# A change to a kernel

A Trainium2 kernel in raw Bass. Each change is traced through the code before it is run; then its result is given, and at the end why.

## The inputs

From the reference program:

~~~python
kernel_name = 'mk_adj_preln_d4_adj_r2_645b92'
~~~

The reference program's inputs, by name, type and shape:

~~~text
x: float32 [64, 128, 128]
adj: float32 [64, 128, 128]
L0_gnn_pool_p: float32 [128]
L0_gnn_W_ih: float32 [384, 128]
L0_gnn_W_hh: float32 [384, 128]
L0_gnn_b_ih: float32 [384]
L0_gnn_b_hh: float32 [384]
L0_gnn_W0: float32 [1, 128, 128]
L1_gnn_W_ioux: float32 [256, 128]
L1_gnn_b_ioux: float32 [256]
L1_gnn_W_iouh: float32 [256, 128]
L1_gnn_b_iouh: float32 [256]
L1_gnn_W_coux: float32 [128, 128]
L1_gnn_b_coux: float32 [128]
L1_gnn_W_couh: float32 [128, 128]
L1_gnn_b_couh: float32 [128]
L2_gnn_eps: float32 [1]
L2_gnn_W1: float32 [128, 256]
L2_gnn_b1: float32 [256]
L2_gnn_W2: float32 [256, 128]
L2_gnn_b2: float32 [128]
L3_gnn_W_rel: float32 [128, 128]
L3_gnn_b_rel: float32 [128]
L3_gnn_W_root: float32 [128, 128]
L3_gnn_ln_gamma: float32 [128]
L3_gnn_ln_beta: float32 [128]
~~~

## The kernel

This version passes the check below. Parts that the changes do not touch are left out, as marked.

~~~python
from contextlib import ExitStack
import concourse.bass as bass
from concourse import mybir
F32 = mybir.dt.float32
BF16 = mybir.dt.bfloat16
ALU = mybir.AluOpType
ACT = mybir.ActivationFunctionType
AX_X = mybir.AxisListType.X
P = 128
# ... lines 10 to 16 stand in the diff
        return
    eng.wait_ge(sem, count)
def pipeline(eng, total, steps):
    last = max(lag for lag, _ in steps)
    def one(s, su, q):
        for lag, step in steps:
            if q is None:
                t = s - lag
                if 0 <= t < total:
                    step(t, t // UN, t % UN)
            else:
                step(q * UN + (su - lag), q + (su - lag) // UN, (su - lag) % UN)
    for s in range(PRO):
        one(s, 0, None)
    with eng.Fori(PRO // UN, total // UN) as q:
        for su in range(UN):
# ... lines 33 to 38 stand in the diff
    return tile[:, bass.ds(t, 1), :].rearrange("p a d -> p (a d)")
def rows(tensor, t):
    if isinstance(t, int):
        return tensor[t, :, :]
    return tensor[bass.ds(t, 1), :, :].rearrange("a n m -> n (a m)")
def part(tile, t, c):
    if isinstance(t, int):
        return tile[:, t, c, :]
    return tile[:, bass.ds(t, 1), c, :].rearrange("p a d -> p (a d)")
def graph_layers(nc, d, out):
    x, adj = d["x"], d["adj"]
    T, N, D = x.shape
# ... lines 51 to 54 left out
    an_scr = nc.dram_tensor("an_scr", (T, N, N), F32, kind="Internal").ap()
    x1_scr = nc.dram_tensor("x1_scr", (T, N, D), F32, kind="Internal").ap()
    h_scr = nc.dram_tensor("h_scr", (T, N, D), F32, kind="Internal").ap()
    with ExitStack() as ctx:
        def sb(name, shape):
            return ctx.enter_context(nc.sbuf_tensor(name, shape, F32))
        def sem(name):
            return ctx.enter_context(nc.semaphore(name))
        banks = [ctx.enter_context(nc.psum_tensor(f"bank{i}", [P, 512], F32)) for i in range(8)]
        ident = sb("ident", [P, P])
# ... lines 65 to 72 stand in the diff
        w2 = sb("w2", [P, 2, P])
        wrr = sb("wrr", [P, 2, P])
        p_bc = sb("p_bc", [P, P])
# ... lines 76 to 78 left out
        bcol = sb("bcol", [P, 16])
        bias = sb("bias", [P, 8])
# ... lines 81 to 86 stand in the diff
        hb_f = sb("hb_f", [P, T, 3 * D // 2])
        adjb = adjb_f[:, :, :].bitcast(BF16).rearrange("p t (c n) -> p t c n", c=3)
        hb = hb_f[:, :, :].bitcast(BF16).rearrange("p t (c n) -> p t c n", c=3)
        x_res = hb_f[:, :, 0:D]
        h_t = sb("h_t", [P, N, T])
# ... lines 92 to 105 stand in the diff
        dsum = sb("dsum", [P, UN, 4])
        cnt = sb("cnt", [P, UN, 4])
# ... lines 108 to 110 left out
        z_s = sb("z_s", [P, P])
# ... lines 112 to 115 left out
        omz_s = sb("omz_s", [P, P])
        m_s = sb("m_s", [P, P])
# ... lines 118 to 125 stand in the diff
        s_xload = [sem("x_head_loaded"), sem("x_rest_loaded")]
        s_wt_ps = sem("w_turned")
# ... lines 128 to 130 left out
        s_rpn = sem("pool_norm_ready")
        s_alone = sem("lone_wait")
        adj_in = [sem(f"adj_in{i}") for i in range(UN)]
        at_out = [sem(f"at_out{i}") for i in range(UN)]
        s_anout = [sem(f"adjn_stored{i}") for i in range(UN)]
        x1_out = [sem(f"x1_stored{i}") for i in range(UN)]
# ... lines 137 to 145 stand in the diff
        xa_ps, xa_sb = sem("xa_product"), sem("xa_copied")
        r_ps, z_ps, n_ps = sem("r_gate_sum"), sem("z_gate_sum"), sem("n_gate_sum")
        r_done, z_done, n_done = sem("r_ready"), sem("z_ready"), sem("n_ready")
        hn_done, pre_done, zo_done, m_done, w_ready, omz_done = (sem("hn_scaled"), sem("n_input_ready"), sem("zw_ready"),
                                                       sem("omz_n_ready"), sem("w_ready"), sem("omz_ready"))
        wt_ps, wn_sb = sem("w_new_turned"), sem("w_new_copied")
        out_ps, x1_done = sem("layer0_product"), sem("x1_ready")
        a1_done, ra_done, a2_done, split_done = (sem("adj_part1"), sem("adj_rest"), sem("adj_part2"),
# ... lines 154 to 160 stand in the diff
        def alone(eng):
            eng.sem_inc(s_alone, 1)
# ... lines 163 to 202 left out
        def slots(width=1):
            first = taken[0]
            taken[0] += UN * width
# ... lines 206 to 216 stand in the diff
        ac_ld = [sem(f"ac_ld{i}") for i in range(UN)]
        o_st = [sem(f"o_st{i}") for i in range(UN)]
        q_x2, q_ae = sem("x2_ready"), sem("adj_eps_ready")
        q_st = [sem(f"q_st{i}") for i in range(3)]
# ... lines 221 to 232 stand in the diff
        NW = 26
        block = ctx.enter_context(nc.Block())
        @block.sync
        def _(sp):
            sp.dma_start(x_res[:, 0:PRO, :], x[0:PRO, :, :].rearrange("t n d -> n t d")).then_inc(s_xload[0], 16)
            loads = [0]
            def w(dst, src):
                sp.dma_start(dst, src).then_inc(s_wload, 16)
                loads[0] += 1
            for i, name in ((W_IH, "L0_gnn_W_ih"), (W_HH, "L0_gnn_W_hh"), (W_IX, "L1_gnn_W_ioux"),
# ... lines 243 to 260 left out
            assert loads[0] == NW - 2, loads
# ... lines 262 to 267 stand in the diff
            def store_at(t, q, u):
                need(sp, at_sb, t + 1)
                dst = rows(at_scr, t)
                sp.dma_start(dst, pa_s[:, u, 1, :]).then_inc(at_out[u], 16)
            def store_adjn(t, q, u):
                need(sp, adjn_done, t + 1)
# ... lines 274 to 282 stand in the diff
            for m in range(NBLK):
                sp.dma_start(coef[:, m, :, :], piece[:, m, :, :]).then_inc(s_coef, 16)
            for g in range(NG):
                for k in range(BLK):
                    src = bass.AP(an_scr.tensor, g * GB * N * N + k * N + BLK,
                                  [[N * N, GB], [BLK * N + BLK, NBLK - 1], [1, BLK]])
                    sp.dma_start(next_r[k * GB:(k + 1) * GB, :, g, :], src).then_inc(s_coef, 16)
            for m in range(NBLK):
                sp.wait_ge(s_hts, m + 1)
                for g in range(NG):
                    dst = bass.AP(h_scr.tensor, g * GB * N * D + m * BLK * D, [[D, BLK], [N * D, GB], [1, D]])
                    sp.dma_start(dst, hnt_s[:, g, :]).then_inc(s_hscr, 16)
                if m < NBLK - 1:
                    sp.wait_ge(s_h3, m + 1)
# ... lines 297 to 299 left out
            def load_ae(t, q, u):
                need(sp, q_ae, t - UN + 1)
                src = rows(at_scr, t)
                sp.dma_start(ae_in[:, u, :], src).then_inc(in_ld[u], 16)
            def load_x(t, q, u):
                need(sp, q_x2, t - UN + 1)
                sp.dma_start(h_in[:, u, :], rows(h_scr, t)).then_inc(in_ld[u], 16)
                sp.dma_start(at(x_res, t), rows(x1_scr, t)).then_inc(in_ld[u], 16)
            def load_ac(t, q, u):
                need(sp, q_cvp, t - UN + 1)
                src = rows(at_scr, t)
                sp.dma_start(ac_in[:, u, :], src).then_inc(ac_ld[u], 16)
            def store_out(t, q, u):
                need(sp, q_o, t + 1)
                dst = rows(out, t)
                sp.dma_start(dst, o_s[:, u, :]).then_inc(o_st[u], 16)
            for u in range(UN):
                sp.wait_ge(at_out[u], 16 * (T // UN))
                sp.wait_ge(x1_out[u], 16 * (T // UN))
# ... lines 319 to 325 stand in the diff
        def _(pool):
            g = nc.gpsimd
            g.memset(mhalf[:, :], -0.5).then_inc(s_const, 1)
            g.memset(epsc[:, :], LN_EPS).then_inc(s_const, 1)
# ... lines 330 to 339 left out
            for k in range(BLK):
                pool.wait_ge(s_const, 8 + k)
# ... lines 342 to 354 stand in the diff
                    need(pool, done, t + 1)
                    if not isinstance(t, int):
                        alone(pool)
# ... lines 358 to 368 stand in the diff
                need(pool, s_xp, m + 1)
                if isinstance(m, int):
                    row = next_r[:, m, :, :]
                else:
                    row = next_r[:, bass.ds(m, 1), :, :].rearrange("p a g i -> p (a g) i")
                    alone(pool)
                for gg in range(NG):
                    last = g.tensor_tensor(bd_s[:, gg, :, :], row[:, gg:gg + 1, :].to_broadcast([P, GB, BLK]),
                                           diag16[:, :].rearrange("p (b a) -> p b a", a=1).to_broadcast([P, GB, BLK]),
                                           ALU.mult)
# ... lines 379 to 386 left out
            def split_states(m):
                need(pool, s_h1, m + 1)
                g.tensor_tensor(hrest[:, :, :], hnt_s[:, :, :], hntb[:, :, 0, :], ALU.subtract).then_inc(s_hr, 1)
                need(pool, s_h2, m + 1)
                g.tensor_tensor(hntb[:, :, 2, :], hrest[:, :, :], hntb[:, :, 1, :], ALU.subtract).then_inc(s_h3, 1)
# ... lines 392 to 396 left out
            def adj_eps(t, q, u):
                need(pool, q_agp, t - UN + 1)
                need(pool, in_ld[u], 48 * (q + 1))
                g.tensor_tensor(ae_s[:, u, :], ae_in[:, u, :], eye_eps[:, :], ALU.add).then_inc(q_ae, 1)
            def x2b(t, q, u):
                need(pool, q_x2, t + 1)
                if not isinstance(t, int):
                    alone(pool)
                g.tensor_tensor(at(x_res, t), x2_s[:, u, :], b2_bc[:, :], ALU.add).then_inc(q_x2b, 1)
            def x3h(t, q, u):
                need(pool, q_h3, t + 1)
                if not isinstance(t, int):
                    alone(pool)
# ... lines 410 to 416 stand in the diff
            a.preload_act_table_set("sigmoid_and_others")
            for c in range(4):
                n = min(4, 13 - 4 * c)
                act.wait_ge(s_wt_ps, c + 1)
                a.activation(w_t[:, 4 * c:4 * c + n, :], banks[c][:, 0:n * P], ACT.Copy).then_inc(s_wt_sb, 1)
            a.activation(bcol[:, :], banks[3][:, P:P + 16], ACT.Copy).then_inc(s_wt_sb, 1)
            act.wait_ge(s_wt_sb, 5)
            a.activation(w_s[:, 0, :], w_t[:, W_0, :], ACT.Copy).then_inc(w_ready, 1)
            act.wait_ge(s_bias, 1)
            act.wait_ge(s_rpn, 1)
            def sig_r(t, q, u):
                need(act, r_ps, t + 1)
                need(act, hn_done, t)
                a.activation(r_s[:, :], bR[:, (u % 2) * P:(u % 2 + 1) * P], ACT.Sigmoid, bias=bias[:, 0:1]).then_inc(r_done, 1)
# ... lines 431 to 439 stand in the diff
                a.activation(n_s[:, :], pre_s[:, :], ACT.Tanh, bias=bcol[:, 2:3]).then_inc(n_done, 1)
            def copy_at(t, q, u):
                need(act, at_out[u], 16 * q)
# ... lines 443 to 452 stand in the diff
                a.activation(th[:, u, :], score[:, u, :], ACT.Tanh, scale=rpn[:, 0:1]).then_inc(th_done, 1)
            def copy_xa(t, q, u):
                need(act, out_ps, t - UN + 1)
                need(act, xa_ps, t + 1)
                a.activation(xa_s[:, u, :], bXA[:, 0:2 * P], ACT.Copy).then_inc(xa_sb, 1)
            def copy_wn(t, q, u):
                need(act, out_ps, t - 1)
# ... lines 460 to 473 stand in the diff
                    alone(act)
                a.activation(part(adjb, t, 0), an_s[:, u, :], ACT.Copy).then_inc(a1_done, 1)
            def split_a2(t, q, u):
                need(act, ra_done, t + 1)
                if not isinstance(t, int):
                    alone(act)
                a.activation(part(adjb, t, 1), ra_s[:, u, :], ACT.Copy).then_inc(a2_done, 1)
            def split_h2(t, q, u):
                need(act, rh_done, t + 1)
                if not isinstance(t, int):
                    alone(act)
                a.activation(part(hb, t, 1), rh_s[:, u, :], ACT.Copy).then_inc(h2_done, 1)
            def copy_ht(t, q, u):
                need(act, wt_ps, min(t + 4, T) if isinstance(t, int) else t + 4)
                need(act, ht_ps, t + 1)
                if isinstance(t, int):
                    dst = h_t[:, :, t:t + 1]
                else:
# ... lines 492 to 500 stand in the diff
                if isinstance(m, int):
# ... lines 502 to 504 left out
                a.activation(ab_s[:, piece * GB:(piece + 1) * GB, :, :].rearrange("p t c i -> p (t c) i"), src,
                             ACT.Copy).then_inc(s_ab, 1)
            act.wait_ge(split_done, T)
            for piece in range(NG):
                next_adj(0, piece)
            def nodes(m, is_last):
                for k in range(BLK):
                    n = m * BLK + k
                    col = slice(k * T, (k + 1) * T)
                    need(act, s_r2p, n + 1)
                    need(act, s_rx, n)
                    a.activation(rg[:, :], bR[:, col], ACT.Sigmoid, bias=bias[:, 2:3]).then_inc(s_r2, 1)
                    need(act, s_z2p, n + 1)
                    need(act, s_hcu, n)
                    a.activation(zg[:, :], bZ[:, col], ACT.Sigmoid, bias=bias[:, 3:4]).then_inc(s_z2, 1)
                    need(act, s_c2p, n + 1)
                    a.activation(hc[:, :], bN[:, col], ACT.Tanh, bias=bias[:, 4:5]).then_inc(s_hc, 1)
                    if k < NG and not is_last:
                        next_adj(m + 1, k)
                    if k == 0 and not (isinstance(m, int) and m == 0):
                        need(act, s_hr, m)
                        a.activation(hntb[:, :, 1, :], hrest[:, :, :], ACT.Copy).then_inc(s_h2, 1)
                need(act, s_hscr, 16 * NG * m)
                need(act, s_htp, m + 1)
                a.activation(hnt_s[:, :, :], bW[:, :], ACT.Copy).then_inc(s_hts, 1)
                if not is_last:
                    need(act, s_hrow, 16 * NG * m)
                    need(act, s_hts, m + 1)
                    a.activation(hntb[:, :, 0, :], hnt_s[:, :, :], ACT.Copy).then_inc(s_h1, 1)
            nodes(0, False)
            with act.Fori(1, NBLK - 1) as m:
                nodes(m, False)
# ... lines 537 to 544 stand in the diff
                a.activation(agg_s[:, u, :], (banks[0], banks[7])[u % 2][:, 0:P], ACT.Copy).then_inc(q_ags, 1)
            def hidden(t, q, u):
# ... lines 547 to 550 left out
                for c in range(2):
                    a.activation(hid_s[:, u // 2, c, :], banks[1][:, 2 * c * P:2 * (c + 1) * P], ACT.Relu,
                                 bias=bcol[:, 12 + c:13 + c]).then_inc(q_his, 1)
# ... lines 554 to 561 stand in the diff
                a.activation(g3_s[:, u, :], banks[3][:, 0:P], ACT.Identity, bias=bcol[:, 15:16],
                             scale=bcol[:, 14:15]).then_inc(q_g3, 1)
            def copy_y1(t, q, u):
# ... lines 565 to 571 stand in the diff
            dve.wait_ge(s_wload, 16 * (NW - 2))
            v.scalar_tensor_tensor(out=junk[:, 0, :], in0=p_bc[:, :], scalar=1.0, in1=p_bc[:, :], op0=ALU.mult,
                                   op1=ALU.mult, accum_out=pn2[:, :]).then_inc(s_setp, 1)
            dve.wait_ge(s_wt_sb, 5)
            v.tensor_tensor(bias[:, 0:2], bcol[:, 0:2], bcol[:, 3:5], ALU.add)
            v.tensor_tensor(bias[:, 2:4], bcol[:, 6:8], bcol[:, 8:10], ALU.add)
            v.tensor_tensor(bias[:, 4:5], bcol[:, 10:11], bcol[:, 11:12], ALU.add)
# ... lines 579 to 586 stand in the diff
                    v.bn_stats(st[:, u, :], src(t, u)).then_inc(st_sem, 1)
                return step
            def aggregate(st, mv, st_sem, mv_sem):
                def step(t, q, u):
                    need(dve, st_sem, t + 1)
                    if not isinstance(t, int):
                        alone(dve)
# ... lines 594 to 607 stand in the diff
                    dve.wait_ge(s_xload[0 if t < PRO else 1], 16)
# ... lines 609 to 626 stand in the diff
                need(dve, sb_ps, t + 1)
                v.tensor_scalar(junk[:, 1, :], bSB[:, 0:P], score[:, u, :], 0.0, ALU.is_gt, ALU.add,
                                accum_out=cnt[:, u, 0:1])
                v.scalar_tensor_tensor(out=junk[:, 2, :], in0=bSB[:, 0:P], scalar=score[:, u, :], in1=below[:, :],
                                       op0=ALU.is_equal, op1=ALU.mult, accum_out=cnt[:, u, 1:2]).then_inc(rk, 1)
            def scale_adj(t, q, u):
                need(dve, s_anout[u], 16 * q)
                need(dve, split_done, t - UN + 1)
                v.tensor_tensor(an_s[:, u, :], adj_s[:, u, :], bSB[:, P:2 * P], ALU.mult).then_inc(adjn_done, 1)
            def rank2(t, q, u):
                need(dve, rk, t * 2 + 1)
                v.tensor_tensor(cnt[:, u, 2:3], cnt[:, u, 0:1], cnt[:, u, 1:2], ALU.add).then_inc(rk, 1)
            def rank3(t, q, u):
# ... lines 640 to 642 left out
                v.tensor_scalar(pa_s[:, u, 0, :], iota[:, :], cnt[:, u, 2:3], th[:, u, :], ALU.is_equal,
                                ALU.mult).then_inc(pick_done, 1)
            def gate_n(t, q, u):
                need(dve, n_ps, t + 1)
                need(dve, r_done, t + 1)
                v.scalar_tensor_tensor(out=hn_s[:, :], in0=bN[:, 2 * P + (u % 2) * P:3 * P + (u % 2) * P],
                                       scalar=bcol[:, 5:6], in1=r_s[:, :],
                                       op0=ALU.add, op1=ALU.mult).then_inc(hn_done, 1)
            def gate_n2(t, q, u):
                need(dve, hn_done, t + 1)
                v.tensor_tensor(pre_s[:, :], hn_s[:, :], bN[:, (u % 2) * P:(u % 2 + 1) * P],
                                ALU.add).then_inc(pre_done, 1)
# ... lines 655 to 660 stand in the diff
                v.tensor_tensor(m_s[:, :], omz_s[:, :], n_s[:, :], ALU.mult).then_inc(m_done, 1)
            def new_w2(t, q, u):
                need(dve, zo_done, t + 1)
                need(dve, wt_ps, t - 1)
                need(dve, m_done, t + 1)
                v.tensor_tensor(w_s[:, (u + 1) % 2, :], m_s[:, :], zw_s[:, :], ALU.add).then_inc(w_ready, 1)
            def x1(t, q, u):
                need(dve, out_ps, t + 1)
                v.tensor_tensor(at(x_res, t), at(x_res, t), bO[:, 0:P], ALU.add).then_inc(x1_done, 1)
            def stats_b(t, q, u):
                need(dve, x1_done, t + 1)
# ... lines 672 to 687 stand in the diff
            def nodes(m, is_last):
                VS = 80
                done = [0]
                def count(ins):
                    done[0] += 1
                    ins.then_inc(s_v, 1)
                    return done[0]
# ... lines 695 to 700 left out
                for k in range(BLK):
# ... lines 702 to 706 left out
                    v.tensor_tensor(rx[:, :], rg[:, :], xp_s[:, k, :], ALU.mult).then_inc(s_rx, 1)
                    need(dve, s_z2, n + 1)
                    c_zx = count(v.tensor_tensor(zx[:, k % 2, :], zg[:, :], xp_s[:, k, :], ALU.mult))
                    v.tensor_scalar(omz2[:, k % 2, :], zg[:, :], -1.0, 1.0, ALU.mult, ALU.add).then_inc(s_hcu, 1)
# ... lines 711 to 723 left out
                    if k < BLK - 1:
                        rest = BLK - 1 - k
                        bank = (bSB, bXA)[k % 2]
# ... lines 727 to 733 left out
                        v.tensor_tensor(xp_s[:, k + 1, :], xp_s[:, k + 1, :], p1[:, k % 2, :], ALU.add).then_inc(s_xpr, 1)
# ... lines 735 to 755 left out
                while done[0] < VS:
                    dve.sem_inc(s_v, VS - done[0])
                    done[0] = VS
# ... lines 759 to 761 left out
            nodes(NBLK - 1, True)
            dve.wait_ge(s_xp, NBLK)
            def x2(t, q, u):
# ... lines 765 to 775 stand in the diff
                need(dve, q_w2p, t + 1)
                v.tensor_tensor(x3_s[:, u, :], at(x_res, t), (banks[2], banks[6])[u % 2][:, 0:P],
                                ALU.add).then_inc(q_x3, 1)
            def spread3(i, src, ready):
                def step(t, q, u):
                    need(dve, ready, t + 1)
                    v.bn_stats(st3[:, i, u, :], src[:, u, :]).then_inc(q_st[i], 1)
# ... lines 783 to 798 stand in the diff
            def finish_b(t, q, u):
                need(dve, o_st[u], 16 * q)
                need(dve, q_x3h, t + 1)
# ... lines 802 to 810 stand in the diff
            pe.wait_ge(s_wload, 16 * (NW - 2))
# ... lines 812 to 818 left out
            def add(out_, l, r, start=False):
                return mm(out_, l, r, start=start, stop=True, skip_group_check=True)
            def turn_adj(t, q, u):
                need(pe, at_sb, t)
                need(pe, adj_in[u], 16 * (q + 1))
                turn(bAT[:, 0:P], adj_s[:, u, :], ident[:, :]).then_inc(at_ps, 1)
# ... lines 825 to 831 stand in the diff
                need(pe, xa_sb, t)
                need(pe, hA, t + 1)
                need(pe, at_sb, t + 1)
                need(pe, pick_done, t + 1)
                mm(bXA[:, 0:2 * P], h_a[:, u, :], pa_s[:, u, :, :].rearrange("p c n -> p (c n)"),
                   start=True, stop=True).then_inc(xa_ps, 1)
            def gru_in(t, q, u):
                if u % 2 == 0:
# ... lines 840 to 846 stand in the diff
                need(pe, w_ready, t + 1)
                c = (u % 2) * P
                add(bR[:, c:c + P], w_t[:, W_HH, :], w_s[:, u % 2, :]).then_inc(r_ps, 1)
                add(bN[:, 2 * P + c:3 * P + c], w_t[:, W_HH + 2, :], w_s[:, u % 2, :]).then_inc(n_ps, 1)
                add(bZ[:, c:c + P], w_t[:, W_HH + 1, :], w_s[:, u % 2, :]).then_inc(z_ps, 1)
            def turn_w(t, q, u):
# ... lines 853 to 856 left out
            def layer0(t, q, u):
# ... lines 858 to 860 left out
            def turn_h(t, q, u):
                need(pe, ht_sb, t)
# ... lines 863 to 870 stand in the diff
                    for i, (c, e) in enumerate(TERMS):
                        if b % GB == 0 and i == 0:
                            need(pe, s_ab, m * NG + b // GB + 1)
                        ins = add(bAT[:, b * BLK:(b + 1) * BLK], hb[:, b, c, :], ab_s[:, b, e, :], b == 0 and i == 0)
                return ins
            def own_part(bank, done, w, m):
                need(pe, done, m * BLK)
                if isinstance(m, int):
# ... lines 879 to 883 left out
            def spread_row(m, k):
# ... lines 885 to 892 left out
                bank = (bSB, bXA)[k % 2]
# ... lines 894 to 897 left out
            pe.wait_ge(hnat, T)
            pe.wait_ge(split_done, T)
# ... lines 900 to 907 left out
            def nodes(m, is_last):
                share = [0, 0, 10, 11, 11, 11, 11, 10]
                b0 = 0
                for k in range(BLK):
                    n = m * BLK + k
                    col = slice(k * T, (k + 1) * T)
# ... lines 914 to 916 left out
                    add(bR[:, col], w_t[:, W_IH1, :], xp_s[:, k, :]).then_inc(s_r2p, 1)
                    add(bZ[:, col], w_t[:, W_IH1 + 1, :], xp_s[:, k, :]).then_inc(s_z2p, 1)
# ... lines 919 to 925 left out
                    add(bN[:, col], w_t[:, W_CH, :], rx[:, :]).then_inc(s_c2p, 1)
# ... lines 927 to 962 left out
            def aggregate(t, q, u):
                need(pe, q_ags, t - 1)
                need(pe, q_h2, t + 1)
                need(pe, q_ae, t + 1)
                mm((banks[0], banks[7])[u % 2][:, 0:P], h2_s[:, u, :], ae_s[:, u, :], start=True,
                   stop=True).then_inc(q_agp, 1)
            def mlp_in(t, q, u):
# ... lines 970 to 973 left out
                two = agg_s[:, u - 1:u + 1, :].rearrange("p a n -> p (a n)")
                mm(banks[1][:, 0:2 * P], w1[:, 0, :], two, start=True, stop=True)
                mm(banks[1][:, 2 * P:4 * P], w1[:, 1, :], two, start=True, stop=True).then_inc(q_hip, 1)
            def mlp_out(t, q, u):
                need(pe, q_x3, t - 1)
                need(pe, q_his, 4 * q + 2 * (u // 2) + 2)
                bank = (banks[2], banks[6])[u % 2]
                col = slice((u % 2) * P, (u % 2 + 1) * P)
                mm(bank[:, 0:P], hid_s[:, u // 2, 0, col], w2[:, 0, :], start=True, stop=False)
                mm(bank[:, 0:P], hid_s[:, u // 2, 1, col], w2[:, 1, :], start=False, stop=True).then_inc(q_w2p, 1)
            def turn_n3(t, q, u):
                need(pe, q_g3, t)
                need(pe, q_n3, t + 1)
                turn(banks[3][:, 0:P], n3_s[:, u, :], ident[:, :]).then_inc(q_n3p, 1)
            def rel_root(t, q, u):
                need(pe, q_cb, t - 1)
                need(pe, q_g3, t + 1)
                add(banks[4 + u % 2][:, 0:2 * P], g3_s[:, u, :], wrr[:, :, :].rearrange("p c n -> p (c n)"),
                    True).then_inc(q_y1p, 1)
            def conv(t, q, u):
# ... lines 994 to 1000 stand in the diff
        'L3_gnn_W_rel', 'L3_gnn_b_rel', 'L3_gnn_W_root', 'L3_gnn_ln_gamma', 'L3_gnn_ln_beta']
# ... lines 1002 to 1016 left out
~~~

## The check

Each version is built for the chip and then run in the instruction-level simulator with its race detector on. The run must end, and the outputs must be finite and agree with the reference within bounds. A version can fail by a data race, a semaphore race, a deadlock, NaN or inf, wrong values, a read of memory that it has not written, or a refusal by the build. The simulator fills memory that was never written with NaN and refuses most reads of bytes that still belong to an earlier tile.

## Change 1, to the kernel above

~~~diff
--- before.py
+++ after.py
@@ -10,7 +10,7 @@
 UN = 4
 BLK = 8
 GB = P // BLK
-PRO = 16
+PRO = 20
 LN_EPS = 1e-5
 def need(eng, sem, count):
     if isinstance(count, int) and count <= 0:
@@ -33,6 +33,8 @@
             one(None, su, q)
     for s in range(total, total + last):
         one(s, 0, None)
+def pairs(q, u):
+    return q * 2 + u // 2 + 1
 def at(tile, t):
     if isinstance(t, int):
         return tile[:, t, :]
@@ -65,8 +67,8 @@
         below = sb("below", [P, P])
         iota = sb("iota", [P, P])
         diag16 = sb("diag16", [P, GB])
-        mhalf = sb("mhalf", [P, 1])
-        epsc = sb("epsc", [P, 1])
+        mhalf = sb("mhalf", [P, 2])
+        epsc = sb("epsc", [P, 2])
         w_nat = sb("w_nat", [P, 13, P])
         w_t = sb("w_t", [P, 13, P])
         w1 = sb("w1", [P, 2, P])
@@ -81,6 +83,7 @@
         eps1 = sb("eps1", [P, 1])
         eye_eps = sb("eye_eps", [P, P])
         junk = sb("junk", [P, 3, P])
+        junk_a = sb("junk_a", [P, P])
         pn2 = sb("pn2", [P, 1])
         rpn = sb("rpn", [P, 1])
         adjb_f = sb("adjb_f", [P, T, 3 * N // 2])
@@ -92,14 +95,13 @@
         coef = sb("coef", [T, NBLK, BLK, BLK])
         next_r = sb("next_r", [P, NBLK - 1, NG, BLK])
         adj_s = sb("adj_s", [P, UN, N])
-        pa_s = sb("pa_s", [P, UN, 2, P])
+        slots1 = sb("slots1", [P, UN, 4, P])
+        pa_s = slots1[:, :, 0:2, :]
         an_s = sb("an_s", [P, UN, N])
-        ra_s = sb("ra_s", [P, UN, N])
-        rh_s = sb("rh_s", [P, UN, D])
+        ra_s, rh_s = slots1[:, :, 2, :], slots1[:, :, 3, :]
         st_a = sb("st_a", [P, UN, 6])
         mv_a = sb("mv_a", [P, UN, 2])
-        rs_a = sb("rs_a", [P, UN, 2])
-        xn_a = sb("xn_a", [P, UN, D])
+        rs_a = sb("rs_a", [P, UN, 3])
         h_a = sb("h_a", [P, UN, D])
         score = sb("score", [P, UN, 1])
         th = sb("th", [P, UN, 1])
@@ -118,8 +120,7 @@
         wn_s = sb("wn_s", [P, 2, P])
         st_b = sb("st_b", [P, UN, 6])
         mv_b = sb("mv_b", [P, UN, 2])
-        rs_b = sb("rs_b", [P, UN, 2])
-        xn_b = sb("xn_b", [P, 2, D])
+        rs_b = sb("rs_b", [P, UN, 3])
         h_b = sb("h_b", [P, UN, D])
         s_const = sem("const_ready")
         s_wload = sem("weights_loaded")
@@ -137,9 +138,9 @@
         s_coef = sem("coef_loaded")
         at_ps, at_sb = sem("at_turned"), sem("at_copied")
         stA, mvA, rsA0, rsA = sem("stats_a"), sem("mean_var_a"), sem("var_eps_a"), sem("rstd_a")
-        xnA, hA = sem("normed_a"), sem("h_a_ready")
+        nmA, hA = sem("mean_rstd_a"), sem("h_a_ready")
         sc_done, th_done = sem("score_ready"), sem("tanh_score_ready")
-        dv = sem("row_sum_steps")
+        sum_done, dv = sem("row_sum_ready"), sem("row_sum_steps")
         sb_ps = sem("score_dinv_spread")
         rk, pick_done = sem("rank_steps"), sem("pick_ready")
         adjn_done = sem("adjn_ready")
@@ -154,7 +155,7 @@
                                                  sem("adj_part3"))
         h1_done, rh_done, h2_done = sem("h_part1"), sem("h_rest"), sem("h_part2")
         stB, mvB, rsB0, rsB = sem("stats_b"), sem("mean_var_b"), sem("var_eps_b"), sem("rstd_b")
-        xnB, hB, hnat = sem("normed_b"), sem("h_b_ready"), sem("h_part3")
+        nmB, hB, hnat = sem("mean_rstd_b"), sem("h_b_ready"), sem("h_part3")
         ht_ps, ht_sb = sem("h_b_turned"), sem("h_t_ready")
         bR, bZ, bN, bAT, bSB, bXA, bW, bO = banks
         W_IH, W_HH, W_0, W_IX, W_IH1, W_CX, W_CH = 0, 3, 6, 7, 9, 11, 12
@@ -206,11 +207,11 @@
             return slot_space[:, first * P:taken[0] * P].rearrange("p (u n) -> p u n", u=UN)
         st3 = sb("st3", [P, 3, UN, 6])
         mv3 = sb("mv3", [P, 3, UN, 2])
-        rs3 = sb("rs3", [P, 3, UN, 2])
+        rs3 = sb("rs3", [P, 3, UN, 3])
         ae_in, ac_in, ae_s = slots(), slots(), slots()
-        x2_s, xn2, h2_s, agg_s, hid_s = slots(), slots(), slots(), slots(), slots(2)
+        x2_s, h2_s, agg_s, hid_s = slots(), slots(), slots(), slots(2)
         hid_s = hid_s.rearrange("p (a c) n -> p a c n", c=2)
-        x3_s, xn3, h3_s, n3_s, g3_s = slots(), slots(), slots(), slots(), slots()
+        x3_s, h3_s, n3_s, g3_s = slots(), slots(), slots(), slots()
         h_in = slots()
         y1_s, cb_s, o_s = slots(), slots(), h_t[:, 0:2 * UN, :].rearrange("p (u c) n -> p u (c n)", u=UN)
         in_ld = [sem(f"graph_in{i}") for i in range(UN)]
@@ -221,12 +222,13 @@
         q_mv = [sem(f"q_mv{i}") for i in range(3)]
         q_ve = [sem(f"q_ve{i}") for i in range(3)]
         q_rs = [sem(f"q_rs{i}") for i in range(3)]
-        q_xn2, q_h2 = sem("xn2_ready"), sem("h2_ready")
+        q_nm = [sem(f"q_nm{i}") for i in range(3)]
+        q_h2 = sem("h2_ready")
         q_x2b = sem("x2b_ready")
         q_agp, q_ags = sem("agg_product"), sem("agg_copied")
         q_hip, q_his = sem("hidden_product"), sem("hidden_ready")
         q_w2p, q_x3 = sem("w2_product"), sem("x3_ready")
-        q_xn3, q_h3, q_x3h, q_n3 = sem("xn3_ready"), sem("h3_ready"), sem("x3h_ready"), sem("n3_ready")
+        q_h3, q_x3h, q_n3 = sem("h3_ready"), sem("x3h_ready"), sem("n3_ready")
         q_n3p, q_g3 = sem("n3_turned"), sem("g3_ready")
         q_y1p, q_y1, q_cvp = sem("y1_product"), sem("y1_copied"), sem("conv_product")
         q_cb, q_o = sem("conv_biased"), sem("out_ready")
@@ -262,6 +264,7 @@
             sp.dma_start(x_res[:, PRO:T, :], x[PRO:T, :, :].rearrange("t n d -> n t d")).then_inc(s_xload[1], 16)
             def load_adj(t, q, u):
                 need(sp, at_ps, t - UN + 1)
+                need(sp, sum_done, t - UN + 1)
                 need(sp, adjn_done, t - UN + 1)
                 src = rows(adj, t)
                 sp.dma_start(adj_s[:, u, :], src).then_inc(adj_in[u], 16)
@@ -274,9 +277,12 @@
                 dst = rows(an_scr, t)
                 sp.dma_start(dst, an_s[:, u, :]).then_inc(s_anout[u], 16)
             def store_x1(t, q, u):
+                need(sp, h1_done, t - UN + 1)
+                if not isinstance(t, int):
+                    alone(sp)
                 need(sp, x1_done, t + 1)
                 sp.dma_start(rows(x1_scr, t), at(x_res, t)).then_inc(x1_out[u], 16)
-            pipeline(sp, T, [(0, load_adj), (3, store_at), (4, store_adjn), (9, store_x1)])
+            pipeline(sp, T, [(0, load_adj), (3, store_at), (5, store_adjn), (10, store_x1)])
             for u in range(UN):
                 sp.wait_ge(s_anout[u], 16 * (T // UN))
             piece = bass.AP(an_scr.tensor, 0, [[N * N, T], [BLK * N + BLK, NBLK], [N, BLK], [1, BLK]])
@@ -319,7 +325,7 @@
             sp.wait_ge(s_hscr, 16 * NG * NBLK)
             sp.wait_ge(s_hrow, 16 * NG * (NBLK - 1))
             sp.wait_ge(s_xp, NBLK)
-            pipeline(sp, T, [(0, load_x), (0, load_ae), (9, load_ac), (13, store_out)])
+            pipeline(sp, T, [(0, load_x), (0, load_ae), (11, load_ac), (16, store_out)])
             for u in range(UN):
                 sp.wait_ge(o_st[u], 16 * (T // UN))
         @block.gpsimd
@@ -342,13 +348,18 @@
                 g.affine_select(out=diag16[:, :], in_=diag16[:, :], compare_op=ALU.not_equal, fill=1.0,
                                 base=-GB * k, pattern=[[-1, GB]], channel_multiplier=1).then_inc(s_const, 1)
             pool.wait_ge(s_setp, 1)
-            g.tensor_tensor(rpn[:, :], pn2[:, :], mhalf[:, :], ALU.pow).then_inc(s_rpn, 1)
+            g.tensor_tensor(rpn[:, :], pn2[:, :], mhalf[:, 0:1], ALU.pow).then_inc(s_rpn, 1)
             def rstd(mv, ve_sem, mv_sem, out_sem, rs):
                 def step(t, q, u):
+                    if u % 2 == 0:
+                        return
+                    two = slice(u - 1, u + 1)
                     need(pool, mv_sem, t + 1)
-                    g.tensor_tensor(rs[:, u, 0:1], mv[:, u, 1:2], epsc[:, :], ALU.add).then_inc(ve_sem, 1)
-                    need(pool, ve_sem, t + 1)
-                    g.tensor_tensor(rs[:, u, 1:2], rs[:, u, 0:1], mhalf[:, :], ALU.pow).then_inc(out_sem, 1)
+                    g.tensor_tensor(rs[:, two, 0:1], mv[:, two, 1:2], epsc[:, 0:2].rearrange("p (a b) -> p a b", b=1),
+                                    ALU.add).then_inc(ve_sem, 1)
+                    need(pool, ve_sem, pairs(q, u))
+                    g.tensor_tensor(rs[:, two, 1:2], rs[:, two, 0:1], mhalf[:, 0:2].rearrange("p (a b) -> p a b", b=1),
+                                    ALU.pow).then_inc(out_sem, 1)
                 return step
             def rest(done, whole, left, parts, i, out_sem):
                 def step(t, q, u):
@@ -358,11 +369,11 @@
                     dst = left[:, u, :] if i == 0 else part(parts, t, 2)
                     g.tensor_tensor(dst, whole[:, u, :], part(parts, t, i), ALU.subtract).then_inc(out_sem, 1)
                 return step
-            pipeline(pool, T, [(8, rstd(mv_b, rsB0, mvB, rsB, rs_b)), (5, rest(a2_done, ra_s, None, adjb, 1, split_done)),
-                               (4, rest(a1_done, an_s, ra_s, adjb, 0, ra_done)),
-                               (10, rest(h2_done, rh_s, None, hb, 1, hnat)),
-                               (9, rest(h1_done, h_b, rh_s, hb, 0, rh_done)),
-                               (1, rstd(mv_a, rsA0, mvA, rsA, rs_a))])
+            pipeline(pool, T, [(6, rest(a1_done, an_s, ra_s, adjb, 0, ra_done)),
+                               (8, rest(a2_done, ra_s, None, adjb, 1, split_done)),
+                               (1, rstd(mv_a, rsA0, mvA, rsA, rs_a)), (9, rstd(mv_b, rsB0, mvB, rsB, rs_b)),
+                               (12, rest(h1_done, h_b, rh_s, hb, 0, rh_done)),
+                               (13, rest(h2_done, rh_s, None, hb, 1, hnat))])
             pool.wait_ge(s_coef, 16 * (NBLK + NG * BLK))
             g.tensor_copy(cf_s[:, :, :], coef[:, 0, :, :]).then_inc(s_cfs, 1)
             def block_work(m):
@@ -410,7 +421,7 @@
                 g.tensor_tensor(at(x_res, t), x3_s[:, u, :], h3_s[:, u, :], ALU.add).then_inc(q_x3h, 1)
             def r3(i):
                 return rstd(mv3[:, i, :, :], q_ve[i], q_mv[i], q_rs[i], rs3[:, i, :, :])
-            pipeline(pool, T, [(1, adj_eps), (1, r3(0)), (6, r3(1)), (1, x2b), (8, r3(2)), (7, x3h)])
+            pipeline(pool, T, [(1, adj_eps), (9, x3h), (1, r3(0)), (7, r3(1)), (10, r3(2)), (1, x2b)])
         @block.scalar
         def _(act):
             a = nc.scalar
@@ -431,9 +442,8 @@
             def sig_z(t, q, u):
                 need(act, z_ps, t + 1)
                 need(act, w_ready, t + 1)
-                col = bZ[:, (u % 2) * P:(u % 2 + 1) * P]
-                a.activation(z_s[:, :], col, ACT.Sigmoid, bias=bias[:, 1:2]).then_inc(z_done, 1)
-                a.activation(omz_s[:, :], col, ACT.Sigmoid, bias=bias[:, 5:6], scale=-1.0).then_inc(omz_done, 1)
+                a.activation(z_s[:, :], bZ[:, (u % 2) * P:(u % 2 + 1) * P], ACT.Sigmoid,
+                             bias=bias[:, 1:2]).then_inc(z_done, 1)
             def tanh_n(t, q, u):
                 need(act, pre_done, t + 1)
                 need(act, m_done, t)
@@ -443,10 +453,16 @@
                 need(act, xa_ps, t - UN + 1)
                 need(act, at_ps, t + 1)
                 a.activation(pa_s[:, u, 1, :], bAT[:, 0:P], ACT.Copy).then_inc(at_sb, 1)
+            def row_sum(t, q, u):
+                need(act, dv, (t - UN + 1) * 3)
+                need(act, sum_done, t)
+                need(act, adj_in[u], 16 * (q + 1))
+                a.activation(junk_a[:, :], adj_s[:, u, :], ACT.Copy, accum_out=dsum[:, u, 0:1]).then_inc(sum_done, 1)
             def relu_a(t, q, u):
                 need(act, xa_ps, t - UN + 1)
-                need(act, xnA, t + 1)
-                a.activation(h_a[:, u, :], xn_a[:, u, :], ACT.Relu).then_inc(hA, 1)
+                need(act, nmA, q * 2 + u // 2 + 1)
+                a.activation(h_a[:, u, :], at(x_res, t), ACT.Relu, bias=rs_a[:, u, 2:3],
+                             scale=rs_a[:, u, 1:2]).then_inc(hA, 1)
             def tanh_score(t, q, u):
                 need(act, pick_done, t - UN + 1)
                 need(act, sc_done, t + 1)
@@ -460,14 +476,17 @@
                 need(act, wt_ps, t + 1)
                 a.activation(wn_s[:, u % 2, :], bW[:, 0:P], ACT.Copy).then_inc(wn_sb, 1)
             def relu_b(t, q, u):
-                need(act, hnat, t - UN + 1)
+                need(act, rh_done, t - UN + 1)
                 need(act, ht_ps, t - UN + 1)
-                need(act, xnB, t + 1)
-                a.activation(h_b[:, u, :], xn_b[:, u % 2, :], ACT.Relu).then_inc(hB, 1)
+                need(act, nmB, q * 2 + u // 2 + 1)
+                a.activation(h_b[:, u, :], at(x_res, t), ACT.Relu, bias=rs_b[:, u, 2:3],
+                             scale=rs_b[:, u, 1:2]).then_inc(hB, 1)
+            def split_h1(t, q, u):
                 need(act, x1_out[u], 16 * (q + 1))
+                need(act, hB, t + 1)
                 if not isinstance(t, int):
                     alone(act)
-                a.activation(part(hb, t, 0), xn_b[:, u % 2, :], ACT.Relu).then_inc(h1_done, 1)
+                a.activation(part(hb, t, 0), h_b[:, u, :], ACT.Copy).then_inc(h1_done, 1)
             def split_a1(t, q, u):
                 need(act, adjn_done, t + 1)
                 if not isinstance(t, int):
@@ -492,9 +511,9 @@
                     alone(act)
                     dst = h_t[:, :, bass.ds(t, 1)]
                 a.activation(dst, bW[:, P:2 * P].rearrange("p (n a) -> p n a", a=1), ACT.Copy).then_inc(ht_sb, 1)
-            pipeline(act, T, [(6, sig_r), (1, copy_at), (4, copy_xa), (6, sig_z), (2, relu_a), (3, tanh_score),
-                              (6, tanh_n), (7, copy_wn), (4, split_a1), (5, split_a2), (9, relu_b),
-                              (10, copy_ht), (10, split_h2)])
+            pipeline(act, T, [(7, sig_r), (4, tanh_score), (7, sig_z), (2, row_sum), (7, tanh_n), (2, copy_at),
+                              (5, copy_xa), (3, relu_a), (11, relu_b), (8, copy_wn), (5, split_a1), (7, split_a2),
+                              (12, split_h1), (11, copy_ht), (13, split_h2)])
             adjb_rows = adjb.rearrange("p t c n -> p (t c) n")
             def next_adj(m, piece):
                 first = slice(piece * GB * 3, (piece + 1) * GB * 3)
@@ -537,8 +556,9 @@
             nodes(NBLK - 1, True)
             def relu2(t, q, u):
                 need(act, q_agp, t - UN + 1)
-                need(act, q_xn2, t + 1)
-                a.activation(h2_s[:, u, :], xn2[:, u, :], ACT.Relu).then_inc(q_h2, 1)
+                need(act, q_nm[0], q * 2 + u // 2 + 1)
+                a.activation(h2_s[:, u, :], x2_s[:, u, :], ACT.Relu, bias=rs3[:, 0, u, 2:3],
+                             scale=rs3[:, 0, u, 1:2]).then_inc(q_h2, 1)
             def copy_agg(t, q, u):
                 need(act, q_hip, (t - UN + 1) // 2 if isinstance(t, int) else 2 * q + (u // 2) - 1)
                 need(act, q_agp, t + 1)
@@ -554,8 +574,14 @@
             def relu3(t, q, u):
                 need(act, q_x3h, t - UN + 1)
                 need(act, q_n3, t - UN + 1)
-                need(act, q_xn3, t + 1)
-                a.activation(h3_s[:, u, :], xn3[:, u, :], ACT.Relu).then_inc(q_h3, 1)
+                need(act, q_nm[1], q * 2 + u // 2 + 1)
+                a.activation(h3_s[:, u, :], x3_s[:, u, :], ACT.Relu, bias=rs3[:, 1, u, 2:3],
+                             scale=rs3[:, 1, u, 1:2]).then_inc(q_h3, 1)
+            def norm_h3(t, q, u):
+                need(act, q_n3p, t - UN + 1)
+                need(act, q_nm[2], q * 2 + u // 2 + 1)
+                a.activation(n3_s[:, u, :], h3_s[:, u, :], ACT.Identity, bias=rs3[:, 2, u, 2:3],
+                             scale=rs3[:, 2, u, 1:2]).then_inc(q_n3, 1)
             def turn_g(t, q, u):
                 need(act, q_cvp, t - UN + 1)
                 need(act, q_n3p, t + 1)
@@ -565,7 +591,8 @@
                 need(act, q_cvp, t - UN + 1)
                 need(act, q_y1p, t + 1)
                 a.activation(y1_s[:, u, :], banks[4 + u % 2][:, 0:P], ACT.Copy).then_inc(q_y1, 1)
-            pipeline(act, T, [(3, copy_agg), (11, copy_y1), (10, turn_g), (2, relu2), (7, relu3), (4, hidden)])
+            pipeline(act, T, [(4, copy_agg), (14, copy_y1), (13, turn_g), (3, relu2), (9, relu3), (12, norm_h3),
+                              (5, hidden)])
         @block.vector
         def _(dve):
             v = nc.vector
@@ -579,8 +606,6 @@
             v.tensor_scalar(eps1[:, :], eps1[:, :], 1.0, None, ALU.add).then_inc(s_setp, 1)
             dve.wait_ge(s_const, 8)
             dve.wait_ge(s_setp, 2)
-            v.tensor_scalar(bias[:, 5:6], bias[:, 1:2], -1.0, None, ALU.mult)
-            v.tensor_scalar(bias[:, 6:7], bias[:, 3:4], -1.0, None, ALU.mult)
             v.tensor_scalar(eye_eps[:, :], ident[:, :], eps1[:, 0:1], None, ALU.mult).then_inc(s_bias, 1)
             def spread_of(src, st, st_sem):
                 def step(t, q, u):
@@ -594,14 +619,19 @@
                     v.bn_aggr(mv[:, u, :], st[:, u, :]).then_inc(mv_sem, 1)
                 return step
             xload = [False]
-            def norm_a(t, q, u):
-                need(dve, hA, t - UN + 1)
-                need(dve, rsA, t + 1)
-                v.tensor_scalar(xn_a[:, u, :], at(x_res, t), mv_a[:, u, 0:1], rs_a[:, u, 1:2], ALU.subtract,
-                                ALU.mult).then_inc(xnA, 1)
+            def mean_rstd(mv, rs, rs_sem, h_sem, out_sem):
+                def step(t, q, u):
+                    if u % 2 == 0:
+                        return
+                    two = slice(u - 1, u + 1)
+                    need(dve, h_sem, t - UN + 1)
+                    need(dve, rs_sem, pairs(q, u))
+                    v.scalar_tensor_tensor(out=rs[:, two, 2:3], in0=mv[:, two, 0:1], scalar=-1.0, in1=rs[:, two, 1:2],
+                                           op0=ALU.mult, op1=ALU.mult).then_inc(out_sem, 1)
+                return step
             def score_a(t, q, u):
-                need(dve, xnA, t + 1)
-                v.scalar_tensor_tensor(out=junk[:, 0, :], in0=xn_a[:, u, :], scalar=0.0, in1=p_bc[:, :], op0=ALU.max,
+                need(dve, hA, t + 1)
+                v.scalar_tensor_tensor(out=junk[:, 0, :], in0=h_a[:, u, :], scalar=1.0, in1=p_bc[:, :], op0=ALU.mult,
                                        op1=ALU.mult, accum_out=score[:, u, :]).then_inc(sc_done, 1)
             def stats_a(t, q, u):
                 if isinstance(t, int):
@@ -609,18 +639,15 @@
                 elif not xload[0]:
                     dve.wait_ge(s_xload[1], 16)
                 spread_of(lambda t, u: at(x_res, t), st_a, stA)(t, q, u)
-            def sum1(t, q, u):
-                need(dve, adj_in[u], 16 * (q + 1))
-                v.tensor_reduce(dsum[:, u, 0:1], adj_s[:, u, :], AX_X, ALU.add).then_inc(dv, 1)
             def sum2(t, q, u):
-                need(dve, dv, t * 4 + 1)
+                need(dve, sum_done, t + 1)
                 v.tensor_scalar(dsum[:, u, 1:2], dsum[:, u, 0:1], 0.0, dsum[:, u, 0:1], ALU.is_equal,
                                 ALU.add).then_inc(dv, 1)
             def sum3(t, q, u):
-                need(dve, dv, t * 4 + 2)
+                need(dve, dv, t * 3 + 1)
                 v.reciprocal(dsum[:, u, 2:3], dsum[:, u, 1:2]).then_inc(dv, 1)
             def sum4(t, q, u):
-                need(dve, dv, t * 4 + 3)
+                need(dve, dv, t * 3 + 2)
                 v.tensor_scalar(dsum[:, u, 3:4], dsum[:, u, 0:1], 0.0, dsum[:, u, 2:3], ALU.not_equal,
                                 ALU.mult).then_inc(dv, 1)
             def rank1(t, q, u):
@@ -655,6 +682,10 @@
             def gate_z(t, q, u):
                 need(dve, z_done, t + 1)
                 v.tensor_tensor(zw_s[:, :], z_s[:, :], w_s[:, u % 2, :], ALU.mult).then_inc(zo_done, 1)
+            def one_minus_z(t, q, u):
+                need(dve, m_done, t)
+                need(dve, z_done, t + 1)
+                v.tensor_scalar(omz_s[:, :], z_s[:, :], -1.0, 1.0, ALU.mult, ALU.add).then_inc(omz_done, 1)
             def new_w(t, q, u):
                 need(dve, omz_done, t + 1)
                 need(dve, n_done, t + 1)
@@ -672,16 +703,11 @@
                 if not isinstance(t, int):
                     alone(dve)
                 spread_of(lambda t, u: at(x_res, t), st_b, stB)(t, q, u)
-            def norm_b(t, q, u):
-                need(dve, h1_done, t - 1)
-                need(dve, rsB, t + 1)
-                v.tensor_scalar(xn_b[:, u % 2, :], at(x_res, t), mv_b[:, u, 0:1], rs_b[:, u, 1:2], ALU.subtract,
-                                ALU.mult).then_inc(xnB, 1)
-            pipeline(dve, T, [(2, norm_a), (2, sum1), (6, gate_n), (2, score_a), (6, gate_n2), (3, rank1),
-                              (2, sum2), (3, scale_adj), (3, rank2), (2, sum3), (6, gate_z), (3, rank3),
-                              (2, sum4), (8, x1), (1, stats_a), (6, new_w), (8, stats_b), (6, new_w2),
-                              (1, aggregate(st_a, mv_a, stA, mvA)), (9, norm_b),
-                              (8, aggregate(st_b, mv_b, stB, mvB))])
+            pipeline(dve, T, [(7, gate_n), (3, sum2), (7, gate_n2), (4, rank1), (7, one_minus_z), (3, sum3),
+                              (2, mean_rstd(mv_a, rs_a, rsA, hA, nmA)), (10, mean_rstd(mv_b, rs_b, rsB, hB, nmB)),
+                              (7, gate_z), (3, sum4), (7, new_w), (4, rank2), (4, scale_adj), (7, new_w2), (3, score_a),
+                              (4, rank3), (9, x1), (1, stats_a), (9, stats_b), (1, aggregate(st_a, mv_a, stA, mvA)),
+                              (9, aggregate(st_b, mv_b, stB, mvB))])
             steps = [0]
             def grouped(ap):
                 return ap.rearrange("p (g b) -> p g b", g=NG)
@@ -765,11 +791,6 @@
                 need(dve, q_x2b, t - UN + 1)
                 need(dve, in_ld[u], 48 * (q + 1))
                 v.tensor_tensor(x2_s[:, u, :], at(x_res, t), h_in[:, u, :], ALU.add).then_inc(q_x2, 1)
-            def norm2(t, q, u):
-                need(dve, q_h2, t - UN + 1)
-                need(dve, q_rs[0], t + 1)
-                v.tensor_scalar(xn2[:, u, :], x2_s[:, u, :], mv3[:, 0, u, 0:1], rs3[:, 0, u, 1:2], ALU.subtract,
-                                ALU.mult).then_inc(q_xn2, 1)
             def x3(t, q, u):
                 need(dve, q_x3h, t - UN + 1)
                 need(dve, q_x2b, t + 1)
@@ -783,16 +804,6 @@
                 return step
             def aggregate3(i):
                 return aggregate(st3[:, i, :, :], mv3[:, i, :, :], q_st[i], q_mv[i])
-            def norm3(t, q, u):
-                need(dve, q_h3, t - UN + 1)
-                need(dve, q_rs[1], t + 1)
-                v.tensor_scalar(xn3[:, u, :], x3_s[:, u, :], mv3[:, 1, u, 0:1], rs3[:, 1, u, 1:2], ALU.subtract,
-                                ALU.mult).then_inc(q_xn3, 1)
-            def norm_h3(t, q, u):
-                need(dve, q_n3p, t - UN + 1)
-                need(dve, q_rs[2], t + 1)
-                v.tensor_scalar(n3_s[:, u, :], h3_s[:, u, :], mv3[:, 2, u, 0:1], rs3[:, 2, u, 1:2], ALU.subtract,
-                                ALU.mult).then_inc(q_n3, 1)
             def finish_a(t, q, u):
                 need(dve, q_cvp, t + 1)
                 v.tensor_tensor(cb_s[:, u, :], banks[4 + u % 2][:, P:2 * P], brel_bc[:, :], ALU.add).then_inc(q_cb, 1)
@@ -802,9 +813,11 @@
                 need(dve, q_cb, t + 1)
                 v.scalar_tensor_tensor(out=o_s[:, u, :], in0=cb_s[:, u, :], scalar=0.0, in1=at(x_res, t),
                                        op0=ALU.max, op1=ALU.add).then_inc(q_o, 1)
-            pipeline(dve, T, [(6, x3), (1, x2), (2, norm2), (7, norm3), (9, norm_h3), (12, finish_a),
-                              (6, spread3(1, x3_s, q_x3)), (1, spread3(0, x2_s, q_x2)), (8, spread3(2, h3_s, q_h3)),
-                              (6, aggregate3(1)), (1, aggregate3(0)), (8, aggregate3(2)), (12, finish_b)])
+            def nm3(i, h_sem):
+                return mean_rstd(mv3[:, i, :, :], rs3[:, i, :, :], q_rs[i], h_sem, q_nm[i])
+            pipeline(dve, T, [(7, x3), (1, x2), (2, nm3(0, q_h2)), (8, nm3(1, q_h3)), (11, nm3(2, q_n3)), (15, finish_a),
+                              (7, spread3(1, x3_s, q_x3)), (1, spread3(0, x2_s, q_x2)), (10, spread3(2, h3_s, q_h3)),
+                              (7, aggregate3(1)), (1, aggregate3(0)), (10, aggregate3(2)), (15, finish_b)])
         @block.tensor
         def _(pe):
             mm, turn = nc.tensor.matmul, nc.tensor.transpose
@@ -825,7 +838,7 @@
             def spread(t, q, u):
                 need(pe, adjn_done, t)
                 need(pe, sc_done, t + 1)
-                need(pe, dv, t * 4 + 4)
+                need(pe, dv, t * 3 + 3)
                 turn(bSB[:, 0:P], score[:, u, :].to_broadcast([P, P]), ident[:, :])
                 turn(bSB[:, P:2 * P], dsum[:, u, 3:4].to_broadcast([P, P]), ident[:, :]).then_inc(sb_ps, 1)
             def pick_rows(t, q, u):
@@ -840,7 +853,7 @@
                     return
                 two = xa_s[:, u - 1:u + 1, 0:P]
                 need(pe, xa_sb, t + 1)
-                for bank, done, w in ((bR, r_done, W_IH), (bZ, omz_done, W_IH + 1), (bN, pre_done, W_IH + 2)):
+                for bank, done, w in ((bR, r_done, W_IH), (bZ, z_done, W_IH + 1), (bN, pre_done, W_IH + 2)):
                     need(pe, done, t - 1)
                     add(bank[:, 0:2 * P].rearrange("p (c n) -> p c n", c=2), w_t[:, w, :], two, True)
             def gru_state(t, q, u):
@@ -863,8 +876,8 @@
                 need(pe, wn_sb, min(t + 3, T) if isinstance(t, int) else t + 3)
                 need(pe, hB, t + 1)
                 turn(bW[:, P:2 * P], h_b[:, u, :], ident[:, :]).then_inc(ht_ps, 1)
-            pipeline(pe, T, [(6, gru_state), (4, pick_rows), (3, spread), (8, layer0), (1, turn_adj), (10, turn_h),
-                             (7, turn_w), (4, gru_in)])
+            pipeline(pe, T, [(7, gru_state), (9, layer0), (5, pick_rows), (4, spread), (2, turn_adj), (11, turn_h),
+                             (8, turn_w), (5, gru_in)])
             TERMS = ((0, 0), (0, 1), (1, 0), (0, 2), (1, 1), (2, 0))
             def gather(m, graphs):
                 for b in graphs:
@@ -994,7 +1007,7 @@
                 need(pe, q_y1, t + 1)
                 need(pe, ac_ld[u], 16 * (q + 1))
                 add(banks[4 + u % 2][:, P:2 * P], ac_in[:, u, :], y1_s[:, u, :]).then_inc(q_cvp, 1)
-            pipeline(pe, T, [(6, mlp_out), (3, aggregate), (12, conv), (10, turn_n3), (4, mlp_in), (11, rel_root)])
+            pipeline(pe, T, [(7, mlp_out), (4, aggregate), (15, conv), (13, turn_n3), (5, mlp_in), (14, rel_root)])
 _INS = ['x', 'adj', 'L0_gnn_pool_p', 'L0_gnn_W_ih', 'L0_gnn_W_hh', 'L0_gnn_b_ih', 'L0_gnn_b_hh', 'L0_gnn_W0',
         'L1_gnn_W_ioux', 'L1_gnn_b_ioux', 'L1_gnn_W_iouh', 'L1_gnn_b_iouh', 'L1_gnn_W_coux', 'L1_gnn_b_coux',
         'L1_gnn_W_couh', 'L1_gnn_b_couh', 'L2_gnn_eps', 'L2_gnn_W1', 'L2_gnn_b1', 'L2_gnn_W2', 'L2_gnn_b2',
~~~

### Trace

1. Hunks in order.
 - `PRO` 16 to 20; new `pairs`; `mhalf`, `epsc` widened to two columns; new `junk_a`.
 - `slots1` holds `pa_s`, `ra_s`, `rh_s`; `xn_a`, `xn_b`, `xn2`, `xn3` go; `rs_*` get a third column.
 - Semaphores: `nmA`, `nmB`, `q_nm`, `sum_done` in; `xnA`, `xnB`, `q_xn2`, `q_xn3` out.
 - Sync: `load_adj` waits on `sum_done`; `store_x1` waits on `h1_done`; new lags.
 - Pool: `rstd` does two tiles per step; order and lags change.
 - Scalar: `row_sum` is new; `relu_a`, `relu_b`, `relu2`, `relu3` normalise through scale and bias; `norm_h3` moves here; `split_h1` is split off; the second sigmoid goes.
 - Vector: `mean_rstd`, `one_minus_z` in; norm steps and `sum1` out; `dv` counts 3 per tile.
 - Tensor: `dv` at 3t+3, `z_done` for bank bZ, new lags.

2. Pair counts. For t=1, q=0, u=1: `pairs` = 1, the first `rstd` increment. For t=5: 2+0+1 = 3, the third. Tile 4 (u=0) also waits for 3. Operands `rs[:, two, 1:2]` and `mv[:, two, 0:1]` are [P,2,1], as is the rearranged `mhalf`. Column 2 is written by `mean_rstd` before any relu, through `nmA`, `nmB` or `q_nm`. Closed.

3. Row sums. `row_sum` writes `dsum[:, u, 0:1]` after `need(act, dv, (t - UN + 1) * 3)`, which is all three steps of tile t-4. `sum2` waits `sum_done` t+1. `adj_s` is reloaded only after `need(sp, sum_done, t - UN + 1)`. `junk_a` is rewritten after `need(act, sum_done, t)`. Closed.

4. Gate z. `one_minus_z` rewrites `omz_s` after `m_done` t; `sig_z` rewrites `z_s` after `w_ready` t+1, and the preceding `new_w2` required `zo_done` and `m_done`, so both readers of `z_s` are past. The tensor engine's bZ reuse waits on `z_done`, the only remaining reader. Closed.

5. Can Pool's `rstd` of tile t overwrite `rs_a[:, u, 1:2]` while `relu_a` of t-4 still reads it? `mvA` comes from `aggregate` at Vector step t+1. Earlier in that step `score_a` for t-2 waits `need(dve, hA, t + 1)`, so relu up to t-2 is finished. Tiles t-5 and t-4 are covered, in the prologue too. For `rs_b`, `x1(t)` waits `out_ps`, produced at Tensor step t+9, after `turn_h` for t-3 waited on `hB` at step t+8. Covered.

6. First-phase aliasing. `split_h1` writes `hb` part 0 over `x_res` of the same t after `x1_out` (store finished) and `hB` (relu finished). `store_x1` now waits `h1_done` t-3, so `x1_out[u]` has one store in flight per wait. `h_b` is rewritten after `rh_done` and `ht_ps`. `rh_s` for t+4 is written at Pool step t+16, after step t+13 waited `h2_done` for t. `ra_s`: step t+10 follows step t+8's wait on `a2_done`. Closed.

7. First-phase progress, Vector step t+3. `sum2(t)` needs `sum_done` from Scalar step t+2; `rank1(t-1)` needs `sb_ps` from Tensor step t+3, whose waits reach `sc_done`, `adjn_done` and `dv` from Vector step t+2. `gate_n(t-4)` needs `n_ps` and `r_done`, first items of their steps. `one_minus_z` needs `z_done`, which follows only `tanh_score(t-1)`, fed by Vector step t+2. No cycle there.

8. Graph phase, x3 side. `relu3` now reads `x3_s` on Scalar. `x3(t)` rewrites it after `need(dve, q_x3h, t - UN + 1)`; `x3h` waits `q_h3`, the increment of `relu3`. So the reader of t-4 is finished. `rs3[:, 1]` is covered by the same chain. `h3_s`, read by `norm_h3`, is protected by `need(act, q_n3, t - UN + 1)`, and `rs3[:, 2]` by that wait through `q_h3`.

9. Graph phase, x2 side. The removed `norm2` read `x2_s` on Vector itself; now `a.activation(h2_s[:, u, :], x2_s[:, u, :], ACT.Relu, ...)` reads it on Scalar. The writer is `v.tensor_tensor(x2_s[:, u, :], at(x_res, t), h_in[:, u, :], ALU.add)`, waiting only on `q_x2b` t-3 and `in_ld[u]` 48(q+1). Does either imply `relu2(t-4)` finished? `x2b` waits `q_x2` only and runs on Pool. The loads wait `q_x2` and `q_ae`; `adj_eps` of t-4 does not wait for `relu2` of t-4. Neither implies it.

10. Is there an indirect path in the steady state? At Vector step t+1, `x3(t-6)` comes first and waits `q_w2p` t-5. That increment is from `mlp_out` at Tensor step t+1, after `aggregate(t-4)` at step t waited `q_h2` t-3. So for t of 6 or more `relu2(t-4)` is finished. Middle trip t=24: x3(18) waits `q_w2p` 19, behind aggregate(20) with `q_h2` 21. Ordered, although only indirectly.

11. The first trips need their own run, since `0 <= t < total` drops x3(-2) and x3(-1).
 - x2(4), Vector step 5, writes slot 0. Its waits are `q_x2b` ≥ 1 (x2b(0), Pool step 1) and `in_ld[0]` ≥ 96.
 - load_x(4) waits `q_x2` ≥ 1; load_ae(4) waits `q_ae` ≥ 1. adj_eps(0) has no `q_agp` wait, its count being negative.
 - Earlier Vector waits: nm3(0) for tile 1 at step 3 asks `q_h2` ≥ -2, skipped, and `q_rs[0]` ≥ 1, from Pool. For tile 3 it asks `q_h2` ≥ 0, skipped, and stands after x2(4) in step 5.
 - The statistics steps wait only on `q_x2`, `q_st[0]`.
 - relu2(0) reads slot 0 after `q_nm[0]` ≥ 1, from Vector step 3.
 Nothing orders that read before x2(4). The same holds for x2(5) against relu2(1) at Vector step 6, since x3(0) first appears at step 7. Pool's adj_eps(4) does wait `q_agp` ≥ 1, but x2(4) waits on no increment behind it.

12. Could program order still protect it? Reader and writer are on different engines; the Trainium skill's architecture page says the engines run in parallel and synchronise only through semaphores, so a likely DMA delay is no ordering. `rs3[:, 0]` is safe by contrast: Pool's adj_eps(4) and adj_eps(5) precede rstd(5).

13. Forecast. Progress, counts and the other moved reads close. The fault is slot 0 of `x2_s`: Scalar's relu2(0) reads it and Vector's x2(4) writes it with no semaphore path, then slot 1 likewise with tiles 1 and 5. It lies in the unrolled prologue on every schedule, so an ordering-based race detector should report a data race; wrong values would appear only if timing also went badly.

Verdict before the run: it fails with a data race (chance of passing: 10 in 100).

### Result

The version failed with a data race.

~~~text
RaceCondition: Single-core race (core 0)
WRITE(adjb_f) without proper synchronization with prior op READ(adjb_f) which is Activation instruction #1461, but this WRITE is only synchronized with Activation instructions through #1460.
Prior Instruction I-3640 : ACT Activation wait:S[q_nm0]>=1 out=[dt.float32@adjb_f_set+2048:[[12288, 128], [1, 128]]] in=[dt.float32@adjb_f_set+1536:[[12288, 128], [1, 128]], dt.float32@rs3_set+2:[[36, 128], [1, 1]], dt.float32@rs3_set+1:[[36, 128], [1, 1]], 0] func=ActivationFunctionType.Relu  update:S[h2_ready]++1
Current Instruction I-6318 : DVE TensorTensor wait:S[graph_in0]>=96 out=[dt.float32@adjb_f_set+1536:[[12288, 128], [1, 128]]] in=[dt.float32@hb_f_set+768:[[12288, 128], [1, 128]], dt.float32@adjb_f_set+6144:[[12288, 128], [1, 128]]] op=AluOpType.add  update:S[x2_ready]++1
~~~

## Trying a fix

Steps 9 and 11 found it: READ I-3640 is relu2(0), raising `h2_ready`; WRITE I-6318 is x2(4), behind `graph_in0`>=96, both at `adjb_f_set+1536`. Vector is known only through Activation #1460, not #1461. `x2` must wait for `q_h2` t-3, covering every slot.

~~~diff
--- before.py
+++ after.py
@@ -790,4 +790,5 @@
             def x2(t, q, u):
                 need(dve, q_x2b, t - UN + 1)
+                need(dve, q_h2, t - UN + 1)
                 need(dve, in_ld[u], 48 * (q + 1))
                 v.tensor_tensor(x2_s[:, u, :], at(x_res, t), h_in[:, u, :], ALU.add).then_inc(q_x2, 1)
~~~

For x2(4) the wait asks `q_h2` >= 1, the increment of relu2(0); later tiles follow alike. Scalar's relu2(t-4) stands in step t-1 and needs Vector only through earlier steps than t+1, so no cycle appears. From tile 6 on, x3's chain already implied this order. No count or space changes. The remaining risk is a second fault hidden by this one, since only the first race was reported. Chance of passing: 88 in 100.

The patched version passed the check.

The run confirms that the added wait removes the reported race. It cures the fault: Vector is now ordered behind the moved reader. It gives up only the overlap in which `x2` could overtake `relu2` of four tiles before, and keeps the rest of the change. The run shows no second fault; the patched version was not run on a chip. The try's phrase "Vector is known only through Activation #1460" is loose: the message says that the write on Vector is ordered behind Activation instructions only through #1460.

## Why change 1 failed

The deciding rule comes from the Trainium skill's architecture page: engines run in parallel and are synchronised only through semaphores.

Before the change `norm2` read `x2_s` on Vector, in the queue of the engine that rewrites it and ahead of `x2(4)`, while `relu2` read `xn2`. The change moved the read to Scalar without a wait for its release.

Nothing else orders the pair, so a chip run is exposed too, though corruption there was not shown by a run.

The trace in hindsight. Step 11 decided it, with steps 9 and 10 setting it up: the forecast named the engines, the slot and the tiles that the run then reported.

One loose remark, harmless: step 7 says that `z_done` "follows only `tanh_score(t-1)`". `sig_r` of the same tile stands ahead of both in Scalar's list, and `sig_z` also waits on `z_ps` and `w_ready`.

The second pair, tiles 1 and 5, follows from the same code but was not reported; the patched version's `q_h2` wait covers it. Step 8's closing of `x3_s` holds by the code: `x3h` waits for `q_h3` before it raises `q_x3h`, so `x3` needs no further wait.

To carry over. When a change moves a buffer's read from the engine that rewrites it to another engine, check that the rewrite is ordered after the new reader's increment, by its own wait or through a chain of waits, and test the first slot reuse in the prologue, where steps of greater lag that order it later have not yet begun.
